# A change to a kernel

A Trainium2 kernel in Tile for eight cores. Each change is traced through the code before it is run; then its result is given, and at the end why.

## The inputs

From the reference program:

~~~python
kernel_name = 'mk_adaln_attn_ffn_d1_seqx_r8_5ad9c4'
~~~

The reference program's inputs, by name, type and shape, before any split over the cores:

~~~text
x: bfloat16 [128, 32, 256]
cond_2048: bfloat16 [128, 256]
L0_cond_rms_weight: bfloat16 [256]
L0_cond_Wk: bfloat16 [256, 256]
L0_cond_Wo: bfloat16 [256, 256]
L0_cond_ln_gamma: bfloat16 [256]
L0_cond_ln_beta: bfloat16 [256]
L0_attn_W_attn: bfloat16 [256, 768]
L0_attn_b_attn: bfloat16 [768]
L0_attn_W_proj: bfloat16 [256, 256]
L0_attn_b_proj: bfloat16 [256]
L0_cond2_W_ih: bfloat16 [256, 768]
L0_cond2_W_hh: bfloat16 [256, 768]
L0_cond2_b_ih: bfloat16 [768]
L0_cond2_b_hh: bfloat16 [768]
L0_ffn_weight: bfloat16 [256, 256]
L0_ffn_scale_weight: bfloat16 [256]
L0_ffn_bias: bfloat16 [256]
~~~

## The kernel

This version passes the check below.

~~~python
import numpy as np
import ml_dtypes
from concourse import bass, mybir
BF = mybir.dt.bfloat16
F32 = mybir.dt.float32
AF = mybir.ActivationFunctionType
OP = mybir.AluOpType
AX = mybir.AxisListType
ROUNDS = [(0, 16), (16, 16)]
CHUNKS = [(0, 8), (8, 8), (16, 8), (24, 4), (28, 1), (29, 2), (31, 1)]
def input_shard_spec():
    return {"x": (("core_a", "core_b", "hbm"), None, None)}
def _pack(d):
    off, arrs, o = {}, [], 0
    for k, a in d.items():
        a = np.asarray(a, dtype=np.float32)
        off[k] = (o, a.shape[1])
        arrs.append(a)
        o += a.shape[1]
    return off, np.concatenate(arrs, axis=1)
def _consts():
    p = np.arange(128)[:, None]
    c = np.arange(512)[None, :]
    c32, c128 = c[:, :32], c[:, :128]
    first = {"BS": (p // 4 == c32), "I128": (p == c128)}
    key, m = p % 32, 2.0 ** (-(8.0 / 32) * 1)
    val = np.where(key <= c32, (key - c32) * m, -30000.0).astype(np.float32)
    hi = val.astype(ml_dtypes.bfloat16).astype(np.float32)
    sel = np.zeros((128, 4))
    sel[0, 0] = sel[0, 2] = sel[1, 2] = sel[0, 3] = 1.0
    sel[1, 1] = sel[1, 3] = 0.5
    second = {
        "TM": (p // 8 == c // 32),
        "I32R": (p % 32 == c128 % 32),
        "I32X": (p % 32 == c // 16),
        "G4": (p // 32 == c128 // 32),
        "ONE32": (p // 32 == c32 // 8),
        "BB": np.where(p < 32, hi, np.where((p < 64) & (key <= c32), val - hi, 0.0)),
        "SEL": sel,
        "FQ": (p // 64 == c32 // 16) & (p % 16 == c32 % 16),
    }
    f = {
        "GM": (p // 8 == c128 // 8),
        "MS": (p % 8 == c[:, :8]),
        "MH": np.where((p // 8) % 4 == c[:, :4], 8.0 ** -0.5, 0.0),
        "MR": (p // 32 == c[:, :4]),
        "MJ": ((p // 16) % 4 == c[:, :4]),
        "EPS": np.full((128, 1), 1e-6),
    }
    (o1, a1), (o2, a2), (o3, a3) = _pack(first), _pack(second), _pack(f)
    return o1, a1.astype(ml_dtypes.bfloat16), o2, a2.astype(ml_dtypes.bfloat16), o3, a3
def kernel(tc, ins, outs):
    nc = tc.nc
    out = outs[0]
    x, cond = ins["x"], ins["cond_2048"]
    o1, a1, o2, a2, o3, a3 = _consts()
    c1_d = nc.inline_tensor(a1, name="c_first")
    c2_d = nc.inline_tensor(a2, name="c_second")
    cf_d = nc.inline_tensor(a3, name="c_f32")
    ET = mybir.EngineType
    with (
        tc.sbuf_pool(name="w", bufs=1) as W,
        tc.sbuf_pool(name="st", bufs=2) as ST,
        tc.psum_pool(name="ps", bufs=1) as PS,
        tc.manual_schedule(engines={ET.PE, ET.Activation, ET.DVE, ET.Pool}),
    ):
        def bank(i, shape=(128, 512), dt=F32):
            return PS.tile(list(shape), dt, tag="b%d" % i, name="b%d" % i)
        def mm(o, l, r, start, stop=True, tp=None):
            nc.tensor.matmul(o, l, r, start=start, stop=stop, skip_group_check=True, tile_position=tp)
        xt = W.tile([128, 4, 256], BF, name="xt")
        c1 = W.tile([128, a1.shape[1]], BF, name="c1")
        c2 = W.tile([128, a2.shape[1]], BF, name="c2")
        cf = W.tile([128, a3.shape[1]], F32, name="cf")
        wk = W.tile([128, 2, 256], BF, name="wk")
        wo = W.tile([128, 2, 256], BF, name="wo")
        watt = W.tile([128, 2, 768], BF, name="watt")
        wproj = W.tile([128, 2, 256], BF, name="wproj")
        wih = W.tile([128, 2, 768], BF, name="wih")
        whh = W.tile([128, 2, 768], BF, name="whh")
        wff = W.tile([128, 2, 256], BF, name="wff")
        wrow = W.tile([2, 128], BF, name="wrow")
        qrow = W.tile([2, 128], BF, name="qrow")
        vrow = W.tile([14, 128], BF, name="vrow")
        brow = W.tile([128, 768], BF, name="brow")
        frow = W.tile([128, 256], BF, name="frow")
        h0r = W.tile([16, 256], BF, name="h0r")
        def wview(n):
            return ins[n].rearrange("(k p) n -> p k n", p=128)
        def rows(n):
            return ins[n].rearrange("(n p) -> n p", p=128)
        def row(n):
            return ins[n].rearrange("(o n) -> o n", o=1)
        zt = W.tile([128, 512], BF, name="zt")
        nc.vector.memset(zt[:], 0.0)
        nc.sync.dma_start(out=xt[:], in_=x.rearrange("(g b) t e -> (b t) g e", g=4))
        nc.scalar.dma_start(out=c1[:], in_=c1_d[:, :])
        nc.sync.dma_start(out=wk[:], in_=wview("L0_cond_Wk"))
        nc.gpsimd.dma_start(out=wrow[:], in_=rows("L0_cond_rms_weight"))
        nc.gpsimd.dma_start(out=qrow[:], in_=cond[1:2, :].rearrange("o (n p) -> (o n) p", p=128))
        nc.sync.dma_start(out=cf[:], in_=cf_d[:, :])
        nc.scalar.preload_act_table_set("natural_log_exp_and_others")
        nc.sync.dma_start(out=wo[:], in_=wview("L0_cond_Wo"))
        nc.sync.dma_start(out=c2[:], in_=c2_d[:, :])
        nc.sync.dma_start(out=watt[:], in_=wview("L0_attn_W_attn"))
        for i, (n, k) in enumerate((("L0_cond_ln_gamma", 2), ("L0_cond_ln_beta", 2), ("L0_attn_b_attn", 6),
                                    ("L0_attn_b_proj", 2), ("L0_ffn_scale_weight", 2))):
            o = (0, 2, 4, 10, 12)[i]
            nc.gpsimd.dma_start(out=vrow[o:o + k, :], in_=rows(n))
        nc.vector.memset(brow[:, 0:384], 0.0)
        nc.vector.memset(brow[:, 384:768], 0.0)
        nc.vector.memset(frow[:], 0.0)
        RR = [W.tile([128, 32], F32, name="R%d" % i) for i in range(4)]
        for r in RR:
            nc.vector.memset(r[:], 0.0)
        nc.sync.dma_start(out=wproj[:], in_=wview("L0_attn_W_proj"))
        nc.sync.dma_start(out=wih[:], in_=wview("L0_cond2_W_ih"))
        nc.sync.dma_start(out=whh[:], in_=wview("L0_cond2_W_hh"))
        nc.gpsimd.dma_start(out=wff[:], in_=wview("L0_ffn_weight"))
        nc.sync.dma_start(out=brow[0:1, :], in_=row("L0_cond2_b_ih"))
        nc.sync.dma_start(out=brow[1:2, :], in_=row("L0_cond2_b_hh"))
        nc.sync.dma_start(out=frow[0:1, :], in_=row("L0_ffn_bias"))
        pid = nc.sync.partition_id()
        nc.sync.dma_start(out=h0r[:], in_=cond[bass.ds(pid * 16, 16), :])
        def C(k):
            src, (o, n) = (c1, o1[k]) if k in o1 else (c2, o2[k])
            return src[:, o:o + n]
        def Cf(k):
            o, n = o3[k]
            return cf[:, o:o + n]
        I128 = C("I128")
        wb = bank(3)
        def warm(n, cols=512):
            for _ in range(n):
                mm(wb[:, 0:cols], zt[:, 0:128], zt[:, 0:cols], start=True)
        whq = W.tile([128, 2, 768], BF, name="whq")
        whn = W.tile([128, 2, 768], BF, name="whn")
        wfs = W.tile([128, 2, 256], BF, name="wfs")
        for dst, gate, f in ((whq, 0, 0.25), (whq, 1, 0.5), (whq, 2, 0.125), (whn, 0, -0.5), (whn, 2, -0.25)):
            gs = slice(gate * 256, gate * 256 + 256)
            nc.gpsimd.tensor_scalar(dst[:, :, gs], whh[:, :, gs], f, 1.0, op0=OP.mult, op1=OP.mult)
        warm(99, 32)
        brp = [bank(kk) for kk in range(2)]
        for kk in range(2):
            for g in range(4):
                mm(brp[kk][:, g * 32: g * 32 + 32],
                   xt[:, g, kk * 128:(kk + 1) * 128], C("BS"), start=(g == 0))
        brT = W.tile([128, 2, 128], BF, name="brT")
        nc.vector.tensor_copy(brT[:, 0, :], brp[0][:, 0:128])
        nc.scalar.copy(brT[:, 1, :], brp[1][:, 0:128])
        wkT = W.tile([128, 2, 256], BF, name="wkT")
        woT = W.tile([128, 2, 256], BF, name="woT")
        def transpose_w(src, tags):
            tps = [bank(tag, (128, 1024), BF) for tag in tags]
            for hk in range(2):
                for ok in range(2):
                    nc.tensor.transpose(tps[hk][:, ok * 128: ok * 128 + 128],
                                        src[:, ok, hk * 128:(hk + 1) * 128], I128)
            return tps
        tpw = transpose_w(wk, (7, 6))
        nc.vector.tensor_copy(wkT[:, 0, :], tpw[0][:, 0:256])
        nc.scalar.copy(wkT[:, 1, :], tpw[1][:, 0:256])
        wqr = W.tile([2, 128], BF, name="wqr")
        nc.vector.tensor_mul(wqr[:], wrow[:], qrow[:])
        kp = bank(1)
        for kk in range(2):
            mm(kp[:, 0:256], brT[:, kk, :], wkT[:, kk, :], start=(kk == 0))
        sq = W.tile([128, 256], BF, name="sq")
        ssq = W.tile([128, 1], F32, name="ssq")
        nc.scalar.activation(sq[:], kp[:, 0:256], AF.Square, accum_out=ssq[:])
        wqp = bank(5, (128, 1024), BF)
        nc.tensor.transpose(wqp[:, 0:2], wqr[:], I128[:2, :2])
        wq = W.tile([128, 2], BF, name="wq")
        nc.vector.tensor_copy(wq[:], wqp[:, 0:2])
        vv = bank(5)
        for hk in range(2):
            for ok in range(2):
                mm(vv[:, hk:hk + 1], wk[:, ok, hk * 128:(hk + 1) * 128], wq[:, ok:ok + 1],
                   start=(hk == 0 and ok == 0))
        vvs = W.tile([128, 2], BF, name="vvs")
        nc.vector.tensor_copy(vvs[:], vv[:, 0:2])
        for kk in range(2):
            mm(vv[:, 8:9], brT[:, kk, :], vvs[:, kk:kk + 1], start=False)
        tpo = transpose_w(wo, (4, 0))
        num = W.tile([128, 1], F32, name="num")
        nc.vector.tensor_copy(num[:], vv[:, 8:9])
        lr = W.tile([128, 1], F32, name="lr")
        rr = W.tile([128, 1], F32, name="rr")
        nc.scalar.activation(lr[:], ssq[:], AF.Ln, scale=1.0 / 256, bias=Cf("EPS"))
        nc.scalar.activation(rr[:], lr[:], AF.Exp, scale=-0.5)
        sr = W.tile([128, 8], F32, name="sr")
        nc.vector.tensor_scalar(sr[:], Cf("MS"), rr[:], num[:], op0=OP.mult, op1=OP.mult)
        sc = W.tile([128, 1], F32, name="sc")
        nc.vector.tensor_mul(sc[:], rr[:], num[:])
        nc.scalar.copy(woT[:, 0, :], tpo[0][:, 0:256])
        nc.vector.tensor_copy(woT[:, 1, :], tpo[1][:, 0:256])
        sp = bank(1)
        mm(sp[:, 0:8], Cf("GM"), sr[:], start=True)
        bwp = bank(2)
        for kk in range(2):
            mm(bwp[:, 0:256], brT[:, kk, :], woT[:, kk, :], start=(kk == 0))
        nm = W.tile([128, 1], F32, name="nm")
        nc.vector.tensor_reduce(nm[:], sp[:, 0:8], axis=AX.X, op=OP.max, negate=True)
        ee = W.tile([128, 8], F32, name="ee")
        den = W.tile([128, 1], F32, name="den")
        es = W.tile([128, 1], F32, name="es")
        nc.scalar.activation(ee[:], sp[:, 0:8], AF.Exp, bias=nm[:], accum_out=den[:])
        nc.scalar.activation(es[:], sc[:], AF.Exp, bias=nm[:])
        brWo = W.tile([128, 256], BF, name="brWo")
        nc.vector.tensor_copy(brWo[:], bwp[:, 0:256])
        xp = [bank(4 + g) for g in range(4)]
        for g in range(4):
            mm(xp[g][:, 0:256], I128, xt[:, g, :], start=True)
        rden = W.tile([128, 1], F32, name="rden")
        nc.vector.reciprocal(rden[:], den[:])
        brWoS = W.tile([128, 256], BF, name="brWoS")
        nc.vector.tensor_scalar(brWoS[:], brWo[:], es[:], rden[:], op0=OP.mult, op1=OP.mult)
        TM = C("TM")
        mv = W.tile([128, 4, 2], F32, name="mv")
        bs = W.tile([128, 4, 6], F32, name="bs")
        lv = W.tile([128, 4], F32, name="lv")
        rs = W.tile([128, 4], F32, name="rs")
        nmr = W.tile([128, 4], F32, name="nmr")
        xh = W.tile([128, 4, 256], BF, name="xh")
        for g in range(4):
            mm(xp[g][:, 0:256], TM[:, g * 128:(g + 1) * 128], brWoS[:], start=False)
        vp = bank(2, (128, 1024), BF)
        nc.tensor.transpose(vp[:, 0:14], vrow[:], I128[:14, :14])
        warm(4)
        def rstd(p):
            s = slice(2 * p, 2 * p + 2)
            nc.scalar.activation(lv[:, s], mv[:, s, 1], AF.Ln, bias=Cf("EPS"))
            nc.scalar.activation(rs[:, s], lv[:, s], AF.Exp, scale=-0.5)
        def nmr_dve(g):
            s = slice(g, g + 1)
            nc.vector.scalar_tensor_tensor(nmr[:, s], mv[:, g, 0:1], -1.0, rs[:, s], op0=OP.mult, op1=OP.mult)
        def xh_act(g):
            s = slice(g, g + 1)
            nc.scalar.activation(xh[:, g, :], xp[g][:, 0:256], AF.Identity, bias=nmr[:, s], scale=rs[:, s])
        def xh_dve(g):
            s = slice(g, g + 1)
            nc.vector.tensor_scalar(xh[:, g, :], xp[g][:, 0:256], mv[:, g, 0:1], rs[:, s], op0=OP.subtract, op1=OP.mult)
        tpk = {}
        def xh_tr(g):
            h, o = g // 2, (g % 2) * 128
            for kk in range(2):
                if (h, kk) not in tpk:
                    tpk[h, kk] = bank(2 * h + kk, (128, 1024), BF)
                nc.tensor.transpose(tpk[h, kk][:, o:o + 128], xh[:, g, kk * 128:(kk + 1) * 128], I128)
        x1T = W.tile([128, 2, 512], BF, name="x1T")
        vc = W.tile([128, 14], F32, name="vc")
        gam, bet = vc[:, 0:2], vc[:, 2:4]
        def x1_half(h):
            cs = slice(h * 256, h * 256 + 256)
            nc.scalar.activation(x1T[:, 0, cs], tpk[h, 0][:, 0:256], AF.Identity, bias=bet[:, 0:1], scale=gam[:, 0:1])
            nc.vector.tensor_scalar(x1T[:, 1, cs], tpk[h, 1][:, 0:256], gam[:, 1:2], bet[:, 1:2], op0=OP.mult, op1=OP.add)
        def bst(g):
            nc.vector.bn_stats(bs[:, g, :], xp[g][:, 0:256])
        def bag(g):
            nc.vector.bn_aggr(mv[:, g, :], bs[:, g, :])
        bv = W.tile([128, 2], BF, name="bv")
        bp = W.tile([128, 2], F32, name="bp")
        bst(0)
        bst(1)
        bag(0)
        nc.vector.tensor_copy(vc[:], vp[:, 0:14])
        bag(1)
        rstd(0)
        bst(2)
        bst(3)
        nc.vector.tensor_copy(bv[:], vc[:, 8:10])
        nmr_dve(0)
        bag(2)
        bag(3)
        xh_act(0)
        xh_dve(1)
        misc = bank(2)
        for ok in range(2):
            for ik in range(2):
                mm(misc[:, ok:ok + 1], wproj[:, ik, ok * 128:ok * 128 + 128], bv[:, ik:ik + 1],
                   start=(ok == 0 and ik == 0))
        xh_tr(0)
        xh_tr(1)
        rstd(1)
        nc.vector.tensor_add(bp[:], misc[:, 0:2], vc[:, 10:12])
        nmr_dve(3)
        xh_dve(2)
        xh_act(3)
        x1_half(0)
        xh_tr(2)
        xh_tr(3)
        x1_half(1)
        qT = W.tile([128, 2, 512], BF, name="qT")
        kT = W.tile([128, 2, 512], BF, name="kT")
        kbd = W.tile([128, 2, 16, 4, 32], BF, name="kbd")
        pk = [bank(4 + hf) for hf in range(2)]
        pq = [bank(6 + hf) for hf in range(2)]
        def qk_mm(dst, off, hf, h):
            cs = slice(h * 256, h * 256 + 256)
            for kk in range(2):
                mm(dst[hf][:, cs], watt[:, kk, off + hf * 128: off + 128 + hf * 128], x1T[:, kk, cs],
                   start=(kk == 0 and h == 0))
        for h in range(2):
            qk_mm(pk, 256, 0, h)
            qk_mm(pq, 0, 0, h)
        for d, o in ((pk, 256), (pq, 0)):
            for h in range(2):
                qk_mm(d, o, 1, h)
        h0 = W.tile([128, 2, 16], BF, name="h0")
        h0q = W.tile([128, 2, 16], BF, name="h0q")
        nc.scalar.activation(kT[:, 0, :], pk[0][:], AF.Identity, bias=vc[:, 6:7])
        nc.vector.tensor_scalar(qT[:, 0, :], pq[0][:], vc[:, 4:5], None, op0=OP.add)
        nc.scalar.activation(kT[:, 1, :], pk[1][:], AF.Identity, bias=vc[:, 7:8])
        nc.scalar.activation(qT[:, 1, :], pq[1][:], AF.Identity, bias=vc[:, 5:6])
        def h0_mm(bk):
            hp = bank(bk, (128, 1024), BF)
            for kk in range(2):
                nc.tensor.transpose(hp[:, kk * 16:kk * 16 + 16], h0r[:, kk * 128:(kk + 1) * 128], I128[:16, :16])
            return hp
        def h0_e(hp):
            v = hp[:, 0:32].rearrange("p (k b) -> p k b", k=2)
            nc.scalar.activation(h0[:], v, AF.Copy, scale=2.0)
            nc.scalar.activation(h0q[:], v, AF.Copy, scale=4.0)
        def kexp(hf, h, eng):
            src = kT[:, hf, :].rearrange("p (b k) -> p b k", k=32)
            if eng == "p":
                nc.gpsimd.tensor_scalar(kbd[:, hf, :, h, :], src, Cf("MH")[:, h:h + 1], 1.0, op0=OP.mult, op1=OP.mult)
            else:
                nc.vector.tensor_scalar(kbd[:, hf, :, h, :], src, Cf("MH")[:, h:h + 1], None, op0=OP.mult)
        qx = [W.tile([128, 32, 4, nq], BF, name="qx%d" % r) for r, (q0, nq) in enumerate(ROUNDS)]
        def qexp(r, hfs=(0, 1), eng="v", js=range(4)):
            q0, nq = ROUNDS[r]
            lo, hi = hfs[0] * 16, hfs[-1] * 16 + 16
            for j in js:
                src = qT[:].rearrange("p f (b q) -> p (f b) q", q=32)[:, lo:hi, q0:q0 + nq]
                if eng == "s":
                    nc.scalar.activation(qx[r][:, lo:hi, j, :], src, AF.Copy, scale=Cf("MR")[:, j:j + 1])
                else:
                    nc.vector.tensor_scalar(qx[r][:, lo:hi, j, :], src, Cf("MR")[:, j:j + 1], None, op0=OP.mult)
        for h in range(4):
            kexp(0, h, "v" if h < 3 else "p")
        qexp(0, (0,))
        kexp(1, 2, "p")
        kexp(1, 3, "p")
        kexp(1, 0, "v")
        kexp(1, 1, "v")
        qexp(0, (1,), js=(0,))
        vcm = W.tile([128, 1024], BF, name="vcm")
        vbd = W.tile([128, 128, 4, 8], BF, name="vbd")
        def v_proj(g):
            pv = bank(2 + g)
            for bb in range(8):
                b = g * 8 + bb
                for kk in range(2):
                    for r in range(4):
                        wv = watt[:, kk, 512:768].rearrange("p (j h d) -> p j h d", h=4, d=8)[:, :, r, :]
                        mm(pv[32 * r:32 * r + 32, bb * 64:bb * 64 + 64],
                           x1T[:, kk, b * 32:b * 32 + 32], wv, start=(bb == 0 and kk == 0), tp=(0, 32 * r))
            return pv
        def v_evac(g, pv):
            nc.scalar.copy(vcm[:, g * 512:(g + 1) * 512], pv[:])
        def vmask(g, r, eng):
            src = vcm[:, g * 512:(g + 1) * 512].rearrange("p (u d) -> p u d", d=8)
            dst = vbd[:, g * 64:(g + 1) * 64, r, :]
            if eng == "s":
                nc.scalar.activation(dst, src, AF.Copy, scale=Cf("MR")[:, r:r + 1])
            elif eng == "v":
                nc.vector.tensor_scalar(dst, src, Cf("MR")[:, r:r + 1], None, op0=OP.mult)
            else:
                nc.gpsimd.tensor_scalar(dst, src, Cf("MR")[:, r:r + 1], 1.0, op0=OP.mult, op1=OP.mult)
        I32R, I32X = C("I32R"), C("I32X")
        P = [W.tile([128, 32, 4, nq], BF, name="P%d" % r) for r, (q0, nq) in enumerate(ROUNDS)]
        Pf = [p[:].rearrange("p f j q -> p (f j q)") for p in P]
        S, dgs, mxs = {}, {}, {}
        def s_bias(r, i, bk):
            q0, nq = ROUNDS[r]
            S[r, i] = bank(bk)
            mm(S[r, i][:].rearrange("p (f q) -> p f q", q=nq), I32R,
               C("BB")[:, q0:q0 + nq].unsqueeze(1).to_broadcast([128, 512 // nq, nq]), start=True)
        def s_mm(r, i):
            q0, nq = ROUNDS[r]
            n = 4 * nq
            for k in range(512 // n):
                f = i * (512 // n) + k
                mm(S[r, i][:, k * n:(k + 1) * n], kbd[:, f // 16, f % 16, :, :].rearrange("p h k -> p (h k)"),
                   qx[r][:, f, :, :].rearrange("p j q -> p (j q)"), start=False)
        def smax(r, i, part=None):
            if (r, i) not in mxs:
                mxs[r, i] = W.tile([128, 16], BF, name="mx%d%d" % (r, i))
            gs = slice(0, 16) if part is None else slice(part * 8, part * 8 + 8)
            nc.vector.tensor_reduce(mxs[r, i][:, gs], S[r, i][:].rearrange("p (b q) -> p b q", q=32)[:, gs, :],
                                    axis=AX.X, op=OP.max, apply_transpose=True, negate=True)
        def sdg(r, i, eng):
            dg = ST.tile([128, 32, 16], BF, name="dg", bufs=4)
            (nc.gpsimd if eng == "p" else nc.vector).tensor_tensor(
                dg[:], mxs[r, i][:].unsqueeze(1).to_broadcast([128, 32, 16]),
                I32X.rearrange("p (q b) -> p q b", b=16), op=OP.mult)
            dgs[r, i] = dg
        def g4(r, i):
            mm(S[r, i][:].rearrange("p (b q) -> p b q", q=32), C("G4"),
               dgs[r, i][:].rearrange("p q b -> p b q"), start=False)
        def pexp(r, i):
            nc.scalar.activation(Pf[r][:, i * 512:(i + 1) * 512], S[r, i][:], AF.Exp)
        wfT = W.tile([128, 2, 256], BF, name="wfT")
        wfq = W.tile([128, 2, 256], BF, name="wfq")
        wfn = W.tile([128, 2, 256], BF, name="wfn")
        attnT = [W.tile([128, 2, 16 * nq], BF, name="attnT%d" % r) for r, (q0, nq) in enumerate(ROUNDS)]
        xnT = W.tile([128, 2, 512], BF, name="xnT")
        AT, RI, SU_, PR = {}, {}, {}, {}
        def su_mm(r, hf, bk):
            q0, nq = ROUNDS[r]
            SU_[r, hf] = bank(bk)
            for j in range(4):
                mm(SU_[r, hf][32 * j:32 * j + 32, 0:16 * nq].rearrange("p (f q) -> p f q", q=nq), C("ONE32"),
                   P[r][:, hf * 16:hf * 16 + 16, j, :], start=True, tp=(0, 32 * j))
        def at_mm(r, hf, bk, bs_=range(16)):
            q0, nq = ROUNDS[r]
            shared = r == 1 and hf == 1
            if shared:
                AT[r, hf] = AT[r, 0][:, 256:512]
            elif bk is not None:
                AT[r, hf] = bank(bk)
            for b in bs_:
                for j in range(4):
                    u = b * 8 + hf * 4 + j
                    f = hf * 16 + b
                    mm(AT[r, hf][32 * j:32 * j + 32, b * nq:(b + 1) * nq],
                       vbd[:, u, :, :].rearrange("p h d -> p (h d)"),
                       P[r][:, f, j, :], start=(b == 0 and not shared), tp=(0, 32 * j))
        LS = {}
        def rinv_ln(r, hf):
            sl = SU_[r, hf][:, 0:16 * ROUNDS[r][1]]
            nc.scalar.activation(sl, sl, AF.Ln)
        def rinv_exp(r, hf):
            n = 16 * ROUNDS[r][1]
            RI[r, hf] = W.tile([128, n], F32, name="ri%d%d" % (r, hf))
            nc.scalar.activation(RI[r, hf][:], SU_[r, hf][:, 0:n], AF.Exp, scale=-1.0)
        RC, RP = {}, {}
        def sums(r, bk):
            nq = ROUNDS[r][1]
            RP[r] = bank(bk)
            for s in range(nq):
                mm(RP[r][:, s * 4:s * 4 + 4], Pf[r][:, s * 128:(s + 1) * 128],
                   C("G4").rearrange("p (h k) -> p h k", k=32)[:, :, 0], start=(s == 0))
        def recip(r, half):
            n = 4 * ROUNDS[r][1]
            if r not in RC:
                RC[r] = (W.tile([128, n], F32, name="rc%d" % r), W.tile([128, n // 4, 4, 4, 8], BF, name="rcx%d" % r))
            cs, ss = slice(half * n // 2, (half + 1) * n // 2), slice(half * n // 8, (half + 1) * n // 8)
            nc.vector.reciprocal(RC[r][0][:, cs], RP[r][:, cs])
            src = RC[r][0][:, cs].rearrange("p (s h) -> p s h", h=4).unsqueeze(3).to_broadcast([128, n // 8, 4, 8])
            for j in range(4):
                nc.gpsimd.tensor_scalar(RC[r][1][:, ss, j, :, :], src, Cf("MJ")[:, j:j + 1], 1.0, op0=OP.mult, op1=OP.mult)
        def spread(r, bk):
            nq = ROUNDS[r][1]
            RP[r, 0] = bank(bk)
            for s in range(nq):
                mm(RP[r, 0][:, s * 32:s * 32 + 32].rearrange("p (f q) -> p f q", q=nq),
                   RC[r][1][:, s].rearrange("p j h d -> p (j h d)"),
                   C("FQ").rearrange("p (f q) -> p f q", q=nq), start=(s == 0))
        def spread_e(r, hf):
            n = 16 * ROUNDS[r][1]
            RI[r, hf] = W.tile([128, n], F32, name="ri%d%d" % (r, hf))
            nc.scalar.copy(RI[r, hf][:], RP[r, 0][:, hf * n:(hf + 1) * n])
        def norm(r, hf):
            n = 16 * ROUNDS[r][1]
            nc.vector.tensor_tensor(attnT[r][:, hf, :], AT[r, hf][:, 0:n], RI[r, hf][:, 0:n], op=OP.mult)
        def proj_x(r, bks):
            q0, nq = ROUNDS[r]
            n = 16 * nq
            tiles = [bank(bk) for bk in bks]
            for ok in range(2):
                split = len(bks) == 2
                PR[r, ok] = tiles[ok][:, 0:n] if split else tiles[0][:, ok * n:(ok + 1) * n]
                for g in range(4):
                    mm(PR[r, ok][:, g * 4 * nq:(g + 1) * 4 * nq].rearrange("p (b t) -> p b t", t=nq),
                       xt[:, g, ok * 128:(ok + 1) * 128],
                       I128.rearrange("p (b t) -> p b t", t=32)[:, :, q0:q0 + nq],
                       start=(g == 0 and (ok == 0 or split)))
        def proj_w(r, ok, ik):
            mm(PR[r, ok], wproj[:, ik, ok * 128:(ok + 1) * 128], attnT[r][:, ik, :], start=False)
        def proj_e(r, ok, eng, lo=0, n=None):
            q0, nq = ROUNDS[r]
            n = nq if n is None else n
            dst = xnT[:, ok, (q0 + lo) * 16:(q0 + lo + n) * 16].rearrange("p (t b) -> p t b", b=16)
            src = PR[r, ok].rearrange("p (b t) -> p t b", t=nq)[:, lo:lo + n, :]
            if eng == "s":
                nc.scalar.activation(dst, src, AF.Identity, bias=bp[:, ok:ok + 1])
            else:
                nc.vector.tensor_scalar(dst, src, bp[:, ok:ok + 1], None, op0=OP.add)
        SEL = C("SEL")
        hs = W.tile([128, 2, 512], BF, name="hs")
        gbk = {}
        def ones(i, n):
            return SEL[:, i:i + 1].to_broadcast([128, n]).rearrange("p (s b) -> p s b", b=16)
        def r_bias(m, bk):
            gbk[0, m] = bank(bk)
            mm(gbk[0, m][:].rearrange("p (s b) -> p s b", b=16), brow[:, m * 128:m * 128 + 128], ones(2, 512), start=True)
        def r_x(s0, ns, kks=(0, 1), ms=(0, 1)):
            for m in ms:
                for kk in kks:
                    mm(gbk[0, m][:, s0 * 16:(s0 + ns) * 16], wih[:, kk, m * 128:m * 128 + 128],
                       xnT[:, kk, s0 * 16:(s0 + ns) * 16], start=False)
        def z_view(k, half):
            return gbk[1, k][:].rearrange("p (s m b) -> p s m b", m=2, b=16)[:, half * 8:half * 8 + 8]
        vb = W.tile([128, 6], F32, name="vb")
        def vb_mm(bk):
            tp = bank(bk)
            for m in range(2):
                mm(tp[:, m:m + 1], brow[:, 256 + m * 128:384 + m * 128], SEL[:, 2:3], start=(m == 0))
                mm(tp[:, 2 + 2 * m:4 + 2 * m], brow[:, 512 + m * 128:640 + m * 128], SEL[:, 1:4:2], start=False)
            return tp
        def copy(eng, dst, src):
            if eng == "s":
                nc.scalar.copy(dst, src)
            else:
                nc.vector.tensor_copy(dst, src)
        def z_seed(k, half, eng, bk=None):
            if bk is not None:
                gbk[1, k] = bank(bk)
            copy(eng, z_view(k, half), vb[:, 0:2].unsqueeze(1).unsqueeze(3).to_broadcast([128, 8, 2, 16]))
        def z_bias(k, half):
            for m in range(2):
                mm(z_view(k, half)[:, :, m, :], brow[:, 256 + m * 128:384 + m * 128], ones(2, 128), start=False)
        def pair_seed(k, bk, ns, eng):
            gbk[2, k] = bank(bk)
            copy(eng, pair_view(k)[:, 0:ns],
                 vb[:, 2:6].rearrange("p (m two) -> p m two", two=2).unsqueeze(1).unsqueeze(3).to_broadcast([128, ns, 2, 16, 2]))
        def pair_bias(k, s0):
            n = (8 - s0) * 16
            for m in range(2):
                for two in range(2):
                    mm(pair_view(k)[:, s0:, m, :, two], brow[:, 512 + m * 128:640 + m * 128], ones((1, 3)[two], n), start=False)
        def z_x(t0, kks=(0, 1), n=8):
            v = gbk[1, (t0 // 8) % 2][:].rearrange("p (s m b) -> p s m b", m=2, b=16)
            s0 = (t0 // 16) * 8 + t0 % 8
            for m in range(2):
                for kk in kks:
                    mm(v[:, s0:s0 + n, m, :], wih[:, kk, 256 + m * 128:256 + m * 128 + 128],
                       xnT[:, kk, t0 * 16:(t0 + n) * 16].rearrange("p (s b) -> p s b", b=16), start=False)
        def pair_view(k):
            return gbk[2, k][:].rearrange("p (s m b two) -> p s m b two", m=2, b=16, two=2)
        def pair_x(k, kks=(0, 1), s0=0, n=8):
            for m in range(2):
                for kk in kks:
                    mm(pair_view(k)[:, s0:s0 + n, m, :, 1], wih[:, kk, 512 + m * 128:512 + m * 128 + 128],
                       xnT[:, kk, k * 128 + s0 * 16:k * 128 + (s0 + n) * 16].rearrange("p (s b) -> p s b", b=16),
                       start=False)
        pv0 = v_proj(0)
        pv1 = v_proj(1)
        v_evac(0, pv0)
        qexp(0, (1,), "s", js=(1, 2, 3))
        v_evac(1, pv1)
        for i in range(2):
            s_bias(0, i, i)
        for i in range(2):
            s_mm(0, i)
        for i in range(2, 4):
            s_bias(0, i, i)
        for i in range(2, 4):
            s_mm(0, i)
        for g in range(2):
            for r in range(4):
                vmask(g, r, "p")
        for ok in range(2):
            nc.gpsimd.tensor_scalar(wfs[:, ok, :], wff[:, ok, :], vc[:, 12 + ok:13 + ok], 0.5, op0=OP.mult, op1=OP.mult)
        smax(0, 0)
        smax(0, 1)
        sdg(0, 0, "v")
        g4(0, 0)
        pexp(0, 0)
        smax(0, 2)
        sdg(0, 1, "v")
        sdg(0, 2, "v")
        hp = h0_mm(4)
        h0_e(hp)
        vbp = vb_mm(6)
        nc.scalar.copy(vb[:], vbp[:, 0:6])
        r_bias(0, 7)
        g4(0, 1)
        pexp(0, 1)
        g4(0, 2)
        pexp(0, 2)
        smax(0, 3)
        sdg(0, 3, "v")
        proj_x(0, (6,))
        s_bias(1, 1, 5)
        su_mm(0, 0, 0)
        rinv_ln(0, 0)
        g4(0, 3)
        pexp(0, 3)
        rinv_exp(0, 0)
        qexp(1, (0,))
        qexp(1, (1,))
        s_bias(1, 0, 4)
        s_mm(1, 0)
        su_mm(0, 1, 2)
        rinv_ln(0, 1)
        rinv_exp(0, 1)
        nc.scalar.preload_act_table(AF.Tanh)
        at_mm(0, 0, 1)
        at_mm(0, 1, 3)
        smax(1, 0)
        sdg(1, 0, "p")
        r_bias(1, 0)
        norm(0, 0)
        proj_w(0, 0, 0)
        proj_w(0, 1, 0)
        norm(0, 1)
        z_seed(0, 0, "s", 2)
        pair_seed(0, 3, 4, "v")
        proj_w(0, 0, 1)
        proj_w(0, 1, 1)
        s_mm(1, 1)
        pair_bias(0, 4)
        proj_e(0, 0, "v", 0, 8)
        proj_e(0, 1, "v", 0, 8)
        smax(1, 1, 0)
        smax(1, 1, 1)
        sdg(1, 1, "p")
        every = [W.tile([128, tn, 256], BF, name="every%d" % i) for i, (t0, tn) in enumerate(CHUNKS)]
        fbk = {}
        with tc.collective(replica_groups=[list(range(8))], shared_outs=[e[:] for e in every],
                           sems=len(CHUNKS)) as cc:
            fill = {e: {t: [] for t in range(34)} for e in "pav"}
            def at(e, t, f, *a):
                fill[e][t].append(lambda: f(*a))
            def run(e, t):
                for f in fill[e][t]:
                    f()
            def sch(t, p=(), act=(), v=()):
                for e, fs in (("p", p), ("a", act), ("v", v)):
                    for f, *args in fs:
                        at(e, t, f, *args)
            def keep(bk, n):
                mm(bank(bk)[:, 0:n], zt[:, 0:128], zt[:, 0:n], start=True)
            sch(0, [(s_bias, 1, 2, 1), (s_mm, 1, 2), (r_x, 4, 4)], [(proj_e, 0, 0, "s", 8, 8), (proj_e, 0, 1, "s", 8, 8)], [(smax, 1, 2, 0)])
            sch(1, [(s_bias, 1, 3, 6), (s_mm, 1, 3), (z_x, 4, (0, 1), 4)], v=[(smax, 1, 2, 1), (sdg, 1, 2, "p")])
            sch(2, [(g4, 1, 0), (pair_x, 0, (0, 1), 4, 4)], [(pexp, 1, 0)], [(smax, 1, 3, 0)])
            sch(3, [(g4, 1, 1), (at_mm, 1, 0, 4, range(7))], [(pexp, 1, 1)], [(smax, 1, 3, 1), (sdg, 1, 3, "p")])
            sch(4, [(at_mm, 1, 0, None, range(7, 9)), (g4, 1, 2), (keep, 5, 256)], [(pexp, 1, 2)])
            sch(5, [(at_mm, 1, 0, None, range(9, 12)), (g4, 1, 3), (keep, 5, 256)], [(pexp, 1, 3)], [(z_seed, 1, 0, "v", 1)])
            sch(6, [(sums, 1, 5), (z_x, 8)], [(pair_seed, 1, 6, 8, "s")], [(recip, 1, 0)])
            sch(7, [(pair_x, 1), (r_x, 8, 8)], v=[(recip, 1, 1)])
            sch(8, [(at_mm, 1, 0, None, range(12, 16)), (at_mm, 1, 1, None, range(8)), (z_bias, 0, 1)])
            sch(9, [(at_mm, 1, 1, None, range(8, 16)), (proj_x, 1, (3,))])
            sch(10, [(spread, 1, 5)], [(spread_e, 1, 0), (spread_e, 1, 1)], [(norm, 1, 0)])
            sch(11, [(proj_w, 1, 0, 0)], [(pair_seed, 2, 5, 8, "s")], [(norm, 1, 1)])
            sch(12, [(proj_w, 1, 1, 0), (proj_w, 1, 0, 1), (proj_w, 1, 1, 1)], [(proj_e, 1, 0, "s")])
            sch(13, [(pair_x, 2, (0,)), (z_x, 16, (0,))], [(proj_e, 1, 1, "s")])
            sch(14, [(pair_x, 2, (1,)), (z_x, 16, (1,))])
            sch(15, [(r_x, 16, 8)])
            sch(17, act=[(pair_seed, 3, 6, 8, "s")])
            sch(18, act=[(z_seed, 1, 1, "s")])
            sch(21, [(pair_x, 3)])
            sch(22, [(z_x, 24)])
            sch(23, [(r_x, 24, 8)])
            def wf_tr():
                fbk["w"] = transpose_w(wfs, (4, 3))
            def wf_e(k):
                nc.scalar.copy(wfT[:, k, :], fbk["w"][k][:, 0:256])
                nc.gpsimd.tensor_scalar(wfq[:, k, :], wfT[:, k, :], 0.5, 1.0, op0=OP.mult, op1=OP.mult)
                nc.gpsimd.tensor_scalar(wfn[:, k, :], wfT[:, k, :], -1.0, 1.0, op0=OP.mult, op1=OP.mult)
            at("p", 16, wf_tr)
            at("a", 16, wf_e, 0)
            at("a", 16, wf_e, 1)
            LAST = len(CHUNKS) - 1
            def halves(ci):
                rows_, fp = CHUNKS[ci][1] * 16, fbk[ci]
                if rows_ <= 32:
                    return [(fp[k % len(fp)][32 * k:32 * k + rows_, 0:128], slice(k * 128, k * 128 + 128), (0, 32 * k))
                            for k in range(2)]
                return [(fp[0][:rows_, 0:256], slice(0, 256), None)]
            def steps(ci):
                t0, tn = CHUNKS[ci]
                return slice(t0 * 16, (t0 + tn) * 16)
            def ffn_bias(ci, bks):
                nt = CHUNKS[ci][1] * 16
                fbk[ci] = [bank(bk) for bk in bks]
                for k, (fp, es, tp) in enumerate(halves(ci)):
                    mm(fp, SEL[:, 0:1].to_broadcast([128, nt]), frow[:, es], start=True, tp=tp)
            def ffn_x(ci):
                hv = halves(ci)
                for kk in range(2):
                    fp, _, tp = hv[kk % len(hv)]
                    mm(fp if tp else fp[:, kk * 128:kk * 128 + 128], xnT[:, kk, steps(ci)], I128, start=False, tp=tp)
            def ffn_mm(ci):
                for kk in range(2):
                    for fp, es, tp in halves(ci):
                        mm(fp, hs[:, kk, steps(ci)], wfT[:, kk, es], start=False, tp=tp)
            def ffn_out(ci):
                t0, tn = CHUNKS[ci]
                mine = W.tile([tn * 16, 256], BF, name="mine%d" % ci)
                for k, (fp, es, tp) in enumerate(halves(ci)):
                    copy("v" if ci == LAST and k == 0 else "s", mine[:, es], fp)
                inc = cc.remote_dma_broadcast_einops(every[ci][:], mine[:], remote_sem=cc.sems[ci],
                                                     repeat="R (t b) e -> S (R b) t e", sizes={"b": 16})
                cc.wait_inc(cc.sems[ci], inc, acquire=[every[ci][:]])
                nc.sync.dma_start(out=out[:, t0:t0 + tn, :], in_=every[ci][:])
            sch(17, [(ffn_bias, 0, (4,)), (ffn_x, 0)])
            sch(18, [(ffn_mm, 0)])
            sch(19, [(ffn_bias, 1, (3,)), (ffn_x, 1)], [(ffn_out, 0)])
            sch(20, [(ffn_mm, 1)], [(ffn_out, 1)])
            sch(24, [(ffn_bias, 2, (4,)), (ffn_x, 2)])
            sch(25, [(ffn_mm, 2)], [(ffn_out, 2)])
            sch(26, [(ffn_bias, 3, (3,)), (ffn_x, 3)])
            sch(27, [(ffn_bias, 4, (4,)), (ffn_x, 4)])
            sch(28, [(ffn_mm, 3)], [(ffn_out, 3)])
            sch(29, [(ffn_mm, 4), (ffn_bias, 5, (3,))], [(ffn_out, 4)])
            sch(30, [(ffn_x, 5), (ffn_bias, 6, (2, 5)), (ffn_x, 6)])
            sch(31, [(ffn_mm, 5)], [(ffn_out, 5)])
            hprev, qcur, nu = h0[:], h0q, None
            for t in range(32):
                rb, zb, pb = (gbk[0, 0], gbk[0, 1]), gbk[1, (t // 8) % 2], gbk[2, t // 8]
                zcol = zb[:].rearrange("p (s m b) -> p s m b", m=2, b=16)[:, (t // 16) * 8 + t % 8]
                rcol = [rb[m][:, t * 16:t * 16 + 16] for m in range(2)]
                pcol = pb[:].rearrange("p (s m b two) -> p s m b two", m=2, b=16, two=2)[:, t % 8]
                def rec(g, w, src, kk, m):
                    l = w[:, kk, g * 256 + m * 128:g * 256 + m * 128 + 128]
                    if g == 2:
                        mm(pcol[:, m], l, src[:, kk, :].unsqueeze(2).to_broadcast([128, 16, 2]), start=False)
                    else:
                        mm(rcol[m] if g == 0 else zcol[:, m, :], l, src[:, kk, :], start=False)
                def seq(w, src, items):
                    for g, kk, m in items:
                        rec(g, w, src, kk, m)
                for g, m in ((2, 0), (2, 1), (0, 0), (0, 1)) if t else ((0, 0), (0, 1), (2, 0), (2, 1)):
                    if t == 0 and g == 0:
                        if m == 0:
                            r_x(0, 4, (0,))
                            pair_x(0, (0,), 0, 4)
                            z_x(0, (0,), 4)
                        r_x(0, 4, (1,), (m,))
                    elif t == 0 and m == 0:
                        pair_x(0, (1,), 0, 4)
                    seq(whq, qcur, [(g, kk, m) for kk in range(2)])
                if t == 0:
                    z_x(0, (1,), 4)
                if nu is not None:
                    for kk in range(2):
                        seq(whn, nu, [(g, kk, m) for g in (0, 2) for m in range(2)])
                for kk in range(2):
                    for m in range(2):
                        rec(1, whq, hprev, kk, m)
                R = RR[2 * (t % 2):2 * (t % 2) + 2]
                for m in range(2):
                    nc.scalar.activation(R[m][:].rearrange("p (b two) -> p b two", two=2)[:, :, 1], rcol[m],
                                         AF.Tanh, scale=0.5)
                Z = ST.tile([128, 2, 16], F32, name="Z")
                nc.scalar.activation(Z[:], zcol, AF.Tanh, scale=0.5)
                so = [rb[m][:, (t - 2) * 16:t * 16] if t > 1 and t not in (7, 15, 23) else ST.tile([128, 32], F32, name="so%d" % m)[:]
                      for m in range(2)]
                N = []
                for m in range(2):
                    pin = pcol[:, m].rearrange("p b two -> p (b two)")
                    nc.vector.tensor_tensor_scan(so[m], R[m][:], pin, 0.0, op0=OP.mult, op1=OP.add)
                    n = ST.tile([128, 16], F32, name="N%d" % m)
                    nc.scalar.activation(n[:], so[m].rearrange("p (b two) -> p b two", two=2)[:, :, 1], AF.Tanh)
                    N.append(n)
                run("p", t)
                run("a", t)
                q = ST.tile([128, 2, 16], BF, name="q")
                nuf = ST.tile([128, 2, 16], BF, name="nuf")
                nc.vector.scalar_tensor_tensor(q[:, :, :], Z[:], 1.0, hprev, op0=OP.add, op1=OP.mult)
                for m in range(2):
                    nc.vector.scalar_tensor_tensor(nuf[:, m, :], Z[:, m, :], -1.0, N[m][:], op0=OP.add, op1=OP.mult)
                hnew = hs[:, :, t * 16:(t + 1) * 16]
                if t == 31:
                    for w, src in ((wfq, q), (wfn, nuf)):
                        for kk in range(2):
                            for fp, es, tp in halves(LAST):
                                mm(fp, src[:, kk, :], w[:, kk, es], start=False, tp=tp)
                    break
                for m in range(2):
                    nc.vector.scalar_tensor_tensor(hnew[:, m, :], q[:, m, :], 0.5, nuf[:, m, :], op0=OP.mult, op1=OP.subtract)
                run("v", t)
                qcur, nu, hprev = q, nuf, hnew
            ffn_out(LAST)
~~~

## The check

Each version is built for the chip and then run in the instruction-level simulator with its race detector on. The run must end, and the outputs must be finite and agree with the reference within bounds. A version can fail by a data race, a semaphore race, a deadlock, NaN or inf, wrong values, a read of memory that it has not written, or a refusal by the build. The simulator fills memory that was never written with NaN and refuses most reads of bytes that still belong to an earlier tile. Tile gives a tile its slot at its first write; tiles of one tag take their slots in the order in which the code first writes them, while other ready work may be reordered; a deadlock over slots is found when the kernel is built.

## Change 1, to the kernel above

~~~diff
--- before.py
+++ after.py
@@ -613,8 +613,9 @@
         proj_w(0, 1, 1)
         s_mm(1, 1)
         pair_bias(0, 4)
-        proj_e(0, 0, "v", 0, 8)
-        proj_e(0, 1, "v", 0, 8)
+        proj_e(0, 0, "v", 0, 4)
+        proj_e(0, 1, "v", 0, 4)
+        proj_e(0, 0, "s", 4, 4)
         smax(1, 1, 0)
         smax(1, 1, 1)
         sdg(1, 1, "p")
@@ -634,7 +635,7 @@
                         at(e, t, f, *args)
             def keep(bk, n):
                 mm(bank(bk)[:, 0:n], zt[:, 0:128], zt[:, 0:n], start=True)
-            sch(0, [(s_bias, 1, 2, 1), (s_mm, 1, 2), (r_x, 4, 4)], [(proj_e, 0, 0, "s", 8, 8), (proj_e, 0, 1, "s", 8, 8)], [(smax, 1, 2, 0)])
+            sch(0, [(s_bias, 1, 2, 1), (s_mm, 1, 2), (r_x, 4, 4)], [(proj_e, 0, 1, "s", 4, 12), (proj_e, 0, 0, "s", 8, 8)], [(smax, 1, 2, 0)])
             sch(1, [(s_bias, 1, 3, 6), (s_mm, 1, 3), (z_x, 4, (0, 1), 4)], v=[(smax, 1, 2, 1), (sdg, 1, 2, "p")])
             sch(2, [(g4, 1, 0), (pair_x, 0, (0, 1), 4, 4)], [(pexp, 1, 0)], [(smax, 1, 3, 0)])
             sch(3, [(g4, 1, 1), (at_mm, 1, 0, 4, range(7))], [(pexp, 1, 1)], [(smax, 1, 3, 1), (sdg, 1, 3, "p")])
@@ -724,18 +725,13 @@
                 def seq(w, src, items):
                     for g, kk, m in items:
                         rec(g, w, src, kk, m)
-                for g, m in ((2, 0), (2, 1), (0, 0), (0, 1)) if t else ((0, 0), (0, 1), (2, 0), (2, 1)):
-                    if t == 0 and g == 0:
-                        if m == 0:
-                            r_x(0, 4, (0,))
-                            pair_x(0, (0,), 0, 4)
-                            z_x(0, (0,), 4)
-                        r_x(0, 4, (1,), (m,))
-                    elif t == 0 and m == 0:
-                        pair_x(0, (1,), 0, 4)
+                for g, m in ((2, 0), (2, 1), (0, 0), (0, 1)):
                     seq(whq, qcur, [(g, kk, m) for kk in range(2)])
                 if t == 0:
-                    z_x(0, (1,), 4)
+                    for kk in range(2):
+                        r_x(0, 4, (kk,))
+                        pair_x(0, (kk,), 0, 4)
+                        z_x(0, (kk,), 4)
                 if nu is not None:
                     for kk in range(2):
                         seq(whn, nu, [(g, kk, m) for g in (0, 2) for m in range(2)])
~~~

### Trace

1. Hunks in diff order.
 - Hunk 1 (before the collective): the two DVE evacuations `proj_e(0, 0, "v", 0, 8)` and `proj_e(0, 1, "v", 0, 8)` shrink to 4 steps each, and an ACT one, `proj_e(0, 0, "s", 4, 4)`, is added. They read PSUM bank 6 (`PR[0, ok]`) and write `xnT`.
 - Hunk 2 (`sch(0, ...)`): the ACT list becomes `(proj_e, 0, 1, "s", 4, 12)`, then `(proj_e, 0, 0, "s", 8, 8)`. It has the same bank and the same destination tile; the PE list is unchanged.
 - Hunk 3 (head of the recurrence): at t == 0 the gate order becomes (2,0),(2,1),(0,0),(0,1), and `r_x(0, 4)`, `pair_x(0, ., 0, 4)`, `z_x(0, ., 4)` run after the `whq` products, kk by kk. It touches the gate banks: `gbk[0,0]` = 7, `gbk[0,1]` = 0, `gbk[1,0]` = 2, `gbk[2,0]` = 3.

2. Coverage of `xnT` by round 0. The destination is `xnT[:, ok, (q0 + lo) * 16:(q0 + lo + n) * 16]` with q0 = 0.
 - ok = 0: DVE columns 0:64, ACT columns 64:128 before the loop, ACT columns 128:256 in trip 0.
 - ok = 1: DVE columns 0:64, then ACT lo = 4, n = 12, so columns 64:256 in trip 0.
 The union is 0:256 for both halves, so no column is lost in the end. The source slice `[:, lo:lo + n, :]` with nq = 16 reaches 4 + 12 = 16, which is in bounds. What remains is when ok = 1 columns 64:128 are written relative to their readers.

3. Legality of the new ACT operand. `nc.scalar.activation(dst, src, AF.Identity, bias=bp[:, ok:ok + 1])` reads fp32 PSUM and writes bf16 SBUF. The Trainium skill's PSUM page allows ScalarE to read PSUM, and the destination is SBUF, so the 4-byte PSUM write rule does not apply. DVE and ACT both read bank 6, and Tile serializes two engines on one bank. `bp` was written long before by `tensor_add(bp[:], misc[:, 0:2], ...)`. This closes.

4. Does bank 6 still hold `PR[0, .]` at the trip-0 evacuations? The next tile of tag b6 is written by `(s_bias, 1, 3, 6)` in `sch(1, ...)`. `run("a", 0)` is traced before `run("p", 1)`, so the old tile's readers are all recorded before its successor. Closed by that placement.

5. Trip 0, the moved input products. They read `xnT[:, kk, 0:64]`: r_x uses s0 = 0, ns = 4; pair_x uses `k * 128 + s0 * 16` = 0 up to 64; z_x uses `t0 * 16:(t0 + n) * 16` = 0:64. Both halves of 0:64 come from the DVE calls before the loop. These reads are covered.

6. Accumulation with the new order. Do the `whq` products arriving before the x products alter a sum?
 - Banks 7 and 0 were opened by `r_bias(..., start=True)` over all 512 columns, so their bits are set.
 - Bank 2: `su_mm(0, 1, 2)` set columns 0:256 on all four quadrants, `z_seed(0, 0, "s", 2)` writes its first 8 × 32 = 256 columns, and adding works there. The x products use s 0..3, columns 0:128.
 - Bank 3: `at_mm(0, 1, 3)` with start on b == 0 set columns 0:256, and `pair_seed(0, 3, 4, "v")` covers 4 × 64 = 256.
 Every matmul here has start=False, so the sum is order-free. `h0q` exists from `h0_e(hp)`. Two interleaved quantities never use start. This closes.

7. Trip 0, the fill list. The loop body calls, in this order:
 `run("p", t)`
 `run("a", t)`
 For t = 0 the "p" list is `(s_bias, 1, 2, 1), (s_mm, 1, 2), (r_x, 4, 4)`. The last expands with s0 = 4, ns = 4, kks = (0, 1), ms = (0, 1) into matmuls whose moving operand is `xnT[:, kk, s0 * 16:(s0 + ns) * 16]`, that is columns 64:128, for kk = 0 and kk = 1.
 Question: who has written `xnT[:, 0, 64:128]` and `xnT[:, 1, 64:128]` by then?

8. For kk = 0, the added `proj_e(0, 0, "s", 4, 4)` before the collective writes columns 64:128, and Tile orders the PE read after it. That half closes.

9. For kk = 1, the only call covering 64:128 is `(proj_e, 0, 1, "s", 4, 12)`. It sits in the ACT list of the same `sch(0, ...)` and is therefore traced by `run("a", 0)`, after the whole of `run("p", 0)`. In the version before, `proj_e(0, 1, "v", 0, 8)` wrote 0:128 ahead of the loop, and the ACT calls then wrote only 128:256, whose first reader is `(z_x, 8)` in trip 6.
 Could the engines' independence let ACT get there first? Tile derives dependencies from the traced access order. A matmul traced before the activation becomes the reader, and the activation a later writer; the recorded edge is write-after-read, so ACT waits for PE. The read therefore precedes the write on every schedule, and it is an ordered pair, not a race.

10. What is in those bytes? `xnT = W.tile([128, 2, 512], BF, name="xnT")` is in a bufs=1 pool under its own name. Its first writer is the DVE call for 0:64, so the slot is held from there; no other tile shares that slot, so no earlier tile's bytes are involved. Searching for other writers of `xnT`: only `proj_e` writes it, and there is no memset. Columns 64:128 of half 1 have never been written when the PE reads them; the simulator's fill there is NaN. The matmul would carry it into `gbk[0, 0]` and `gbk[0, 1]` columns 64:128, which are `rcol` for t = 4..7, so the damage would reach the outputs if the run continued.

11. Does anything fail earlier? The trip-0 x products read 0:64 only (step 5). `s_bias(1, 2, 1)` and `s_mm(1, 2)` use bank 1, `kbd` and `qx[1]`, unchanged. The later trips 1 (`z_x, 4`) and 2 (`pair_x, 0, ..., 4, 4`) come after `run("a", 0)` and see 64:128 written. No wait was removed and no semaphore touched, and the edge of step 9 makes no cycle: PE's `r_x(4, 4)` waits only on work traced earlier, and ACT waits on it.

12. Weighing. One fault stands and it is certain: the kk = 1 matmuls of `(r_x, 4, 4)` in trip 0 read `xnT[:, 1, 64:128]` before its sole writer, `(proj_e, 0, 1, "s", 4, 12)`. The first event is the read of never-written memory itself; a NaN in the r-gate bank is its consequence, and the nearest alternative label. The forecast is a failure by a read of unwritten memory.

Verdict before the run: it reads memory that it has not written, or goes out of bounds (chance of passing: 3 in 100).

### Result

The version read memory that it had not written, or went out of bounds.

~~~text
concourse.bass_interp.WorkerFailure: Worker process crashed during simulation: 1 (exit code 1), 2 (exit code 1), 3 (exit code 1), 4 (exit code 1), 5 (exit code 1), 6 (exit code 1), 7 (exit code 1), 8 (exit code 1)
Worker 1 raised RuntimeError: Attempt to read data for sbuf tensor xnT_471 (id: 77) accessed memory that's uninitialized
(The other workers' errors are in this exception's `raised`, and on stderr.)
~~~

## Trying a fix

Steps 9 and 10 found this fault: the message's uninitialized `xnT_471` is the `xnT` half 1, columns 64:128, that `(r_x, 4, 4)` reads in trip 0. The repair can put that reader after `(proj_e, 0, 1, "s", 4, 12)`; trip 1 does so and keeps the wide evacuation.

~~~diff
--- before.py
+++ after.py
@@ -636,6 +636,6 @@
             def keep(bk, n):
                 mm(bank(bk)[:, 0:n], zt[:, 0:128], zt[:, 0:n], start=True)
-            sch(0, [(s_bias, 1, 2, 1), (s_mm, 1, 2), (r_x, 4, 4)], [(proj_e, 0, 1, "s", 4, 12), (proj_e, 0, 0, "s", 8, 8)], [(smax, 1, 2, 0)])
-            sch(1, [(s_bias, 1, 3, 6), (s_mm, 1, 3), (z_x, 4, (0, 1), 4)], v=[(smax, 1, 2, 1), (sdg, 1, 2, "p")])
+            sch(0, [(s_bias, 1, 2, 1), (s_mm, 1, 2)], [(proj_e, 0, 1, "s", 4, 12), (proj_e, 0, 0, "s", 8, 8)], [(smax, 1, 2, 0)])
+            sch(1, [(s_bias, 1, 3, 6), (s_mm, 1, 3), (r_x, 4, 4), (z_x, 4, (0, 1), 4)], v=[(smax, 1, 2, 1), (sdg, 1, 2, "p")])
             sch(2, [(g4, 1, 0), (pair_x, 0, (0, 1), 4, 4)], [(pexp, 1, 0)], [(smax, 1, 3, 0)])
             sch(3, [(g4, 1, 1), (at_mm, 1, 0, 4, range(7))], [(pexp, 1, 1)], [(smax, 1, 3, 1), (sdg, 1, 3, "p")])
~~~

Every reader of columns 64:128 now follows `run("a", 0)`, where both halves are complete. The r-gate sums for steps 4 to 7 are first read in trip 4, and the scan outputs kept in banks 7 and 0 begin in trip 2 at columns 0:32, so trip 1 is early enough. No tile, slot or semaphore is added. The remaining risk is a fault in the reordered trip-0 head, which the first crash could have hidden; its seeds and bits look sound. Chance of passing: 93 in 100.

The patched version passed the check.

The run confirms that moving `(r_x, 4, 4)` to trip 1 removes the unwritten read, and that the reordered trip-0 head passes with it; the patched version was not run on a chip. The patch cures the fault and gives up only those products' place in trip 0. A `proj_e(0, 1, "s", 4, 4)` before the collective would be another place to mend; no run tested it.

## Why change 1 failed

The deciding rule, that dependencies follow the traced access history, comes from Tile's description; the missing write comes from the code. `proj_e(0, 1, "v", 0, 8)`, which wrote 0:128 before the loop, protected the earlier kernel. A chip would be harmed (not run): the matmuls would add products of leftover SBUF bytes into the r-gate columns of `rcol` for t = 4..7.

The trace in hindsight. Steps 7 to 10 decided it, and they hold, as does step 9's point that the pair is ordered, not racing. Recounted: lo 4 plus n 12 ends at step 16, so these 12 steps are columns 64:256; `r_x` with s0 = 4, ns = 4 covers 64:128; 8 × 32 = 256 columns are seeded in bank 2 and 4 × 64 = 256 in bank 3. The first run stopped at this read, so among the runs only that of the patched version, which keeps the reordered sums of step 6, supports them.

To carry over. When an evacuation is moved into a per-trip list, compare its columns with every reader traced before its new place, in that trip or before it: under Tile, a read traced before the write that should feed it is ordered ahead of that write and gets what the bytes held before, here memory never written.
